# A change to a kernel

A Trainium2 kernel in raw Bass. Each change is traced through the code before it is run; then its result is given, and at the end why.

## The inputs

From the reference program:

~~~python
kernel_name = 'mk_lm_tower_d1_tok_ids1024_r4_8096b7'
~~~

The reference program's inputs, by name, type and shape:

~~~text
x: int32 [32, 128]
L0_tok_emb_W: float32 [256, 64]
L0_tok_emb_b: float32 [256]
L0_tok_Wq: float32 [256, 256]
L0_tok_bq: float32 [256]
L0_tok_Wk: float32 [256, 256]
L0_tok_bk: float32 [256]
L0_tok_Wv: float32 [256, 256]
L0_tok_bv: float32 [256]
L0_tok_Wo: float32 [256, 256]
L0_tok_bo: float32 [256]
L0_attn_Wq: float32 [256, 256]
L0_attn_Wk: float32 [256, 256]
L0_attn_Wv: float32 [256, 256]
L0_attn_Wbeta: float32 [256, 16]
L0_attn_Wg: float32 [256, 256]
L0_attn_Wout: float32 [256, 256]
L0_attn_ln_g: float32 [256]
L0_attn_ln_b: float32 [256]
L0_ffn_gate_w: float32 [32, 256]
L0_ffn_gate_b: float32 [32]
L0_ffn_w1: float32 [32, 257, 1024]
L0_ffn_w2: float32 [32, 1025, 256]
~~~

## The kernel

This version passes the check below. Parts that the changes do not touch are left out, as marked.

~~~python
import concourse.bass as bass
from concourse import mybir
from contextlib import ExitStack
F32 = mybir.dt.float32
I32 = mybir.dt.int32
ALU = mybir.AluOpType
ACT = mybir.ActivationFunctionType
AX = mybir.AxisListType
P = 128
B, T = 32, 128
E, C = 256, 64
H, D = 16, 16
X, HID, TOPK = 32, 1024, 8
KT = E // P
# ... lines 15 to 23 stand in the diff
HT = HID // P
EPS = 1e-5
BIG = 1e30
START = 16
class Chain:
    def __init__(self, eng, sem):
        self.eng, self.sem, self.base, self.k, self.i, self.per, self.first = eng, sem, 0, 0, None, 0, 0
# ... lines 31 to 34 left out
    def link(self, ins):
        self.k += 1
        ins.then_inc(self.sem, 1)
        self.eng.wait_ge(self.sem, self.value())
    def enter(self, i, per, first=0):
        self.base, self.k, self.i, self.per, self.first = self.base + self.k, 0, i, per, first
# ... lines 41 to 43 left out
def tower(nc, a, out):
    with ExitStack() as life:
        sems = {}
        fresh = []
        def sem(name):
            assert name not in sems, name
            sems[name] = life.enter_context(nc.semaphore(name))
            if "chain" not in name:
                fresh.append(sems[name])
            return sems[name]
        def sb(ctx, name, shape, dt=F32, side=None):
            return ctx.enter_context(nc.sbuf_tensor(name, shape, dt, **({"side": side} if side else {})))
        def pb(ctx, name, width):
            return ctx.enter_context(nc.psum_tensor(name, [P, width], F32))
        def start(sp):
            for s in fresh:
# ... lines 60 to 66 stand in the diff
        m["mhalf"] = sb(life, "mhalf", [P, PAIRS])
        for name, shape in (("w_out", [P, KT, E]), ("lng", [P, E]), ("lnb", [P, E]), ("gw", [X, E]), ("gb", [P, 1])):
            m[name] = sb(life, name, shape)
        tables = life.enter_context(ExitStack())
        m["h_tab"] = sb(tables, "h_tab", [P, PAIRS, E], side="right")
        m["g_tab"] = sb(tables, "g_tab", [P, PAIRS, E], side="right")
# ... lines 73 to 88 stand in the diff
            recurrence(nc, a, m, sem, lambda n, s, d=F32: sb(mid, n, s, d), lambda n, w: pb(mid, n, w))
        held.close()
        for name, shape in (("h2", [P, B, E]), ("picked", [P, QUADS, T]), ("merged", [P, KT, X, B]),
                            ("b1_sb", [X, HID]), ("b2_sb", [X, E])):
            m[name] = sb(life, name, shape)
        weights = life.enter_context(ExitStack())
# ... lines 95 to 117 left out
    for _ in range(3):
# ... lines 119 to 123 left out
def token_attention(nc, a, m, sem, sb):
    ident, onehot, h_tab = m["ident"], m["onehot"], m["h_tab"]
# ... lines 126 to 133 left out
    col_head = sb("col_head", [P, GB])
    row_half = sb("row_half", [P, 2])
    ident64 = sb("ident64", [P, C])
    cnt, stats6, same_half = m["cnt"], m["stats6"], m["same_half"]
# ... lines 138 to 148 left out
    with ExitStack() as ctx:
        ps = [ctx.enter_context(nc.psum_tensor(f"s_ps{i}", [P, 512], F32)) for i in range(8)]
        block = ctx.enter_context(nc.Block())
# ... lines 152 to 154 left out
        emb_ok, q_mm, q_ok, k_ok = (sem(n) for n in ("emb_ok", "q_mm", "q_ok", "k_ok"))
# ... lines 156 to 158 left out
        def _(sp):
            m["start"](sp)
            for s in range(2):
                src = a["x"].rearrange("(r s) t -> s r t", s=2)[s]
                sp.dma_start(tok[s * C:(s + 1) * C], src.partition_broadcast(C)).then_inc(ld_x, 16)
            for n, w in enumerate(("L0_tok_Wq", "L0_tok_Wk", "L0_tok_Wv", "L0_tok_Wo")):
                sp.dma_start(w_nat[:, n], a[w].rearrange("(k p) i -> p k i", p=P)).then_inc(ld_w, 16)
        @block.scalar
        def _(act):
# ... lines 168 to 173 left out
            for n in range(4):
                act.wait_ge(w_tp, START + n + 1)
                nc.scalar.copy(w_t[:, n], ps[n][:].rearrange("p (k o) -> p k o", k=KT)).then_inc(w_cp, 1)
# ... lines 177 to 185 left out
        def _(pool):
            pch = Chain(pool, sem("p_chain0"))
# ... lines 188 to 193 left out
            pch.link(nc.gpsimd.memset(m["mhalf"][:], -0.5))
            for s in range(2):
                pch.link(nc.gpsimd.memset(row_half[s * C:(s + 1) * C, s:s + 1], 1.0))
                pch.link(nc.gpsimd.memset(row_half[s * C:(s + 1) * C, 1 - s:2 - s], 0.0))
            pch.link(nc.gpsimd.memset(col_head[:], 1.0))
            pch.link(nc.gpsimd.affine_select(out=col_head[:], in_=col_head[:], compare_op=ALU.is_ge, fill=0.0,
# ... lines 200 to 205 stand in the diff
            nc.gpsimd.tensor_tensor(ident64[:], ident[:, 0:C], ident[:, C:P], ALU.add).then_inc(masks, 1)
        @block.vector
        def _(dve):
            ch = Chain(dve, vch)
            dve.wait_ge(ld_e, START + 96)
            for k in range(KT):
# ... lines 212 to 219 left out
            nc.vector.tensor_scalar(cnt1[:], cnt[:], 1.0, None, ALU.max).then_inc(c1_ok, 1)
            nc.vector.tensor_scalar(absent[:], cnt[:], 1.0, 0.0, ALU.subtract, ALU.min)
            dve.wait_ge(q_mm, START + 1)
# ... lines 223 to 225 left out
            last.then_inc(q_ok, 1)
# ... lines 227 to 232 left out
            last.then_inc(k_ok, 1)
            dve.wait_ge(ln_ok, START + 1)
            ch.link(nc.vector.scalar_tensor_tensor(cnt1[:], absent[:], BIG, cnt1[:], ALU.mult, ALU.add))
            nc.vector.tensor_tensor(log_diag[:], ident64[:].unsqueeze(1).broadcast_to([P, PAIRS, C]),
                                    cnt1[:].unsqueeze(2).broadcast_to([P, PAIRS, C]), ALU.mult).then_inc(c_dg, 1)
            dve.wait_ge(e_tp, START + 1)
            ch.link(nc.vector.tensor_tensor(v_tab[:], ps[5][:, 0:E], bv_b[:], ALU.add))
            half = row_half[:].unsqueeze(1)
# ... lines 241 to 246 left out
        def _(pe):
# ... lines 248 to 282 left out
    with ExitStack() as ctx:
        def sbx(n, s):
            return ctx.enter_context(nc.sbuf_tensor(n, s, F32))
# ... lines 286 to 297 left out
        block = ctx.enter_context(nc.Block())
        def par(name):
            return [sem(f"{name}{i}") for i in range(2)]
        lg_ok, ex_ok, pt_mm, pt_ok, cx_mm, cx_ok, ct_mm, ct_ok, y_mm, y_ok = (
            par(n) for n in ("lg_ok", "ex_ok", "pt_mm", "pt_ok", "cx_mm", "cx_ok", "ct_mm", "ct_ok", "y_mm", "y_ok"))
        sc_ok = par("sc_ok")
        TURNS = PAIRS // 2
        @block.sync
        def _(sp):
            m["start"](sp)
        @block.gpsimd
        def _(pool):
            with nc.gpsimd.Fori(0, TURNS) as i:
                for s in range(2):
                    pool.wait_ge(ex_ok[s], START + i)
                    nc.gpsimd.tensor_tensor(logit[s][:], score[:],
                                            logc[:, bass.ds(2 * i + s, 1)].broadcast_to([P, H, C]), ALU.add)\
                        .then_inc(sc_ok[s], 1)
        @block.vector
        def _(dve):
# ... lines 318 to 357 left out
        def _(act):
# ... lines 359 to 367 left out
            def copy_context(i, s):
                act.wait_ge(ct_mm[s], START + i + 1)
                act.wait_ge(y_mm[s], START + i)
                nc.scalar.copy(cx_t[s][:].rearrange("p k c -> p (k c)"), ps_y[s][:, 0:E]).then_inc(ct_ok[s], 1)
# ... lines 372 to 390 left out
        def _(pe):
# ... lines 392 to 411 left out
            def project(i, s):
                pe.wait_ge(ct_ok[s], START + i + 1)
                for k in range(KT):
                    last = nc.tensor.matmul(ps_y[s][:, E:2 * E], cx_t[s][:, k], w_t[:, 3, k],
                                            start=k == 0, stop=k == KT - 1)
                last.then_inc(y_mm[s], 1)
            def step(t, new=True, old=True):
# ... lines 419 to 423 left out
                if old:
                    for s in range(2):
                        transpose_context(t - 1, s)
                    for s in range(2):
                        project(t - 1, s)
            step(0, old=False)
# ... lines 430 to 460 stand in the diff
    dm = sb("dm", [P, PAIRS])
    mean_row, var_row = sb("mean_row", [P, PAIRS]), sb("var_row", [P, PAIRS])
    ex2 = sb("ex2", [P, PAIRS])
    mean_b = sb("mean_b", [P, PAIRS])
    varb = sb("varb", [P, PAIRS])
    rstd_b = sb("rstd_b", [P, PAIRS])
# ... lines 467 to 469 left out
    with ExitStack() as ctx:
        ps = ctx.enter_context(nc.psum_tensor("st_ps", [P, 2, 512], F32))
        block = ctx.enter_context(nc.Block())
        ld_a, w_ok, sum_mm = (sem(n) for n in ("ld_a", "w_ok", "sum_mm"))
        @block.sync
        def _(sp):
            m["start"](sp)
            for n, w in enumerate(("L0_attn_Wq", "L0_attn_Wk", "L0_attn_Wv", "L0_attn_Wg")):
                sp.dma_start(w_all[:, :, n * E:(n + 1) * E], a[w].rearrange("(k p) o -> p k o", p=P)).then_inc(ld_a, 16)
            sp.dma_start(w_all[:, :, 4 * E:], a["L0_attn_Wbeta"].rearrange("(k p) o -> p k o", p=P)).then_inc(ld_a, 16)
            sp.wait_ge(ld_a, START + 16 * 5)
        @block.vector
        def _(dve):
# ... lines 483 to 486 left out
            nc.vector.tensor_tensor(wm[:, 0], wn[:], mean_r, ALU.mult).then_inc(w_ok, 1)
# ... lines 488 to 492 left out
            nc.vector.tensor_tensor(wm[:, 1], wn[:], ex2[:], ALU.mult).then_inc(w_ok, 1)
# ... lines 494 to 502 left out
        def _(pe):
            for n in range(2):
                pe.wait_ge(w_ok, START + n + 1)
                nc.tensor.matmul(ps[:, n, 0:PAIRS], same_half[:], wm[:, n], start=True, stop=True).then_inc(sum_mm, 1)
    with ExitStack() as ctx:
        def sbx(n, s):
            return ctx.enter_context(nc.sbuf_tensor(n, s, F32))
        x1 = [sbx(f"x1_{i}", [P, E]) for i in range(2)]
        x1_t = [sbx(f"x1_t{i}", [P, KT, P]) for i in range(2)]
        raw = [sbx(f"raw{i}", [P, 2 * E]) for i in range(2)]
        sq = [sbx(f"sq{i}", [P, 2 * H, D]) for i in range(2)]
        norm2 = [sbx(f"norm2_{i}", [P, 2 * H]) for i in range(2)]
        newton = [sbx(f"newton{i}", [P, 2 * H]) for i in range(2)]
# ... lines 516 to 536 stand in the diff
            ch = Chain(dve, sem("v_chain3"))
            def rows(i, s, r):
                h = h_tab[:, bass.ds(r, 1)]
                ch.link(nc.vector.tensor_scalar(h, h, mean_b[:, bass.ds(r, 1)], rstd_b[:, bass.ds(r, 1)],
                                                ALU.subtract, ALU.mult))
                dve.wait_ge(xt_mm[s], START + i)
                nc.vector.tensor_scalar(x1[s][:].unsqueeze(1), h, mean_1[:, bass.ds(r, 1)], rstd_1[:, bass.ds(r, 1)],
# ... lines 544 to 551 stand in the diff
                    .then_inc(vg_free[s], 1)
            def norms(i, s):
                dve.wait_ge(sq_ok[s], START + i + 1)
# ... lines 555 to 566 stand in the diff
                    if new:
                        rows(t, s, 2 * t + s)
                for s in range(2):
# ... lines 570 to 593 stand in the diff
                act.wait_ge(xt_mm[s], START + i + 1)
                act.wait_ge(pj_mm[s], START + i)
                nc.scalar.copy(x1_t[s][:].rearrange("p k c -> p (k c)"), ps_x[s][:, 0:E]).then_inc(xt_ok[s], 1)
            def squares(i, s):
                act.wait_ge(pj_mm[s], START + i + 1)
                act.wait_ge(tb_ok[s], START + i)
                nc.scalar.activation(beta[s][:], ps_x[s][:, E:E + H], ACT.Sigmoid)
# ... lines 601 to 630 stand in the diff
                pe.wait_ge(x_ok[s], START + i + 1)
                pe.wait_ge(sg_ok[s], START + i)
                for k in range(KT):
                    last = nc.tensor.transpose(ps_x[s][:, k * P:(k + 1) * P], x1[s][:, k * P:(k + 1) * P], ident[:])
                last.then_inc(xt_mm[s], 1)
            def project(i, s):
                pe.wait_ge(xt_ok[s], START + i + 1)
                pe.wait_ge(sq_ok[1 - s], START + i + s)
                pe.wait_ge(vg_free[1 - s], START + i + s)
                for dst, lo, n in ((ps_qk[:], 0, 2 * E), (ps_vg[:], 2 * E, 2 * E), (ps_x[s][:, E:E + H], 4 * E, H)):
                    for k in range(KT):
# ... lines 642 to 826 stand in the diff
    eng.dma_start(m["lnb"][:], bcast_rows(a["L0_attn_ln_b"])).then_inc(done, 16)
    eng.dma_start(m["gw"][:], a["L0_ffn_gate_w"]).then_inc(done, 16)
    for j in range(QB):
        eng.dma_start(m["gb"][j * X:(j + 1) * X], a["L0_ffn_gate_b"].unsqueeze(1)).then_inc(done, 16)
def load_quad(eng, m, i):
    eng.dma_start(m["ao"][:].rearrange("p j k t -> p (j k) t"),
                  m["rec_out"][bass.ds(QB * i, QB)].rearrange("b (k p) t -> p (b k) t", p=P)).then_inc(m["o_ld"], 16)
def recurrent_outputs(nc, a, m, sem, sb, replace_tables):
    ident, onehot, h_tab, g_tab, mhalf = m["ident"], m["onehot"], m["h_tab"], m["g_tab"], m["mhalf"]
    h2, picked, merged, rec_out = m["h2"], m["picked"], m["merged"], m["rec_out"]
    w_out, lng, lnb, gw, gb = m["w_out"], m["lng"], m["lnb"], m["gw"], m["gb"]
    gw_t = sb("gw_t", [P, KT, X])
    hot = sb("hot_q", [P, QB, T])
# ... lines 840 to 860 left out
    with ExitStack() as ctx:
        ps_a = ctx.enter_context(nc.psum_tensor("pq_a", [P, QB, E], F32))
# ... lines 863 to 871 left out
        o_ld, o_w, o_st = m["o_ld"], m["o_w"], m["o_st"]
# ... lines 873 to 875 left out
        pch, ch = Chain(nc.gpsimd, sem("p_chain1")), Chain(nc.vector, sem("v_chain5"))
        def sync_program(sp, tail):
            m["start"](sp)
            if tail:
                for h in range(2):
                    load_w1(sp, a, QB, h, m["w1_sb"][1], w1_ld[1])
# ... lines 882 to 888 stand in the diff
            with nc.sync.Fori(1, 3) as i:
                load(i)
            load_bias(sp, a, m, wbias)
            for h in range(2):
                load_w1(sp, a, 0, h, m["w1_sb"][0], w1_ld[0])
            for h in range(2):
# ... lines 895 to 897 left out
        def scalar_head(act):
            act.wait_ge(o_gwt, START + 1)
            nc.scalar.copy(gw_t[:], ps_z[:, 0, 0:KT * X].rearrange("p (k x) -> p k x", k=KT)).then_inc(o_gwt_ok, 1)
            act.wait_ge(hot_zero, START + 1)
        def scalar_program(act, tail):
# ... lines 903 to 910 left out
            def copy_picks(i):
                act.wait_ge(o_pt, START + i + 1)
                nc.scalar.copy(pm_t[:], ps_g[:, 1, 0:P]).then_inc(o_ptok, 1)
            def copy_merged(i):
                act.wait_ge(o_mm, START + i + 1)
                for k in range(KT):
                    ins = nc.scalar.copy(merged[:, k, :, bass.ds(QB * i, QB)],
                                         ps_g[:, 2, k * P:(k + 1) * P].rearrange("p (j x) -> p x j", j=QB))
                ins.then_inc(o_mc, 1)
# ... lines 920 to 923 left out
            def copy_h2(i):
                for h in range(2):
                    act.wait_ge(o_h, START + 2 * i + h + 1)
                    nc.scalar.copy(h2[:, bass.ds(QB * i + 2 * h, 2)], ps_h[:, 2 * h:2 * h + 2]).then_inc(o_hc, 1)
# ... lines 928 to 930 left out
            def entries(i):
                act.wait_ge(o_h, START + 2 * i)
                for s in range(2):
                    rows = slice(s * C, (s + 1) * C)
                    last = nc.scalar.copy(hot[rows, s::2], onehot[rows, bass.ds(2 * i, 2)])
                last.then_inc(o_hot, 1)
                nc.scalar.copy(hq[:], h_tab[:, bass.ds(2 * i, 2)]).then_inc(o_hot, 1)
# ... lines 938 to 963 left out
        def gpsimd_program(pool, tail):
# ... lines 965 to 967 left out
            def scale(i):
# ... lines 969 to 975 left out
            def step(t, new=True, old=True, older=True):
                if new:
                    root(0, t)
                    scale(t)
                if old:
                    root(1, t - 1)
                if older:
                    keep_picks(t - 2)
# ... lines 984 to 1149 left out
        for tail in (False, True):
            if tail:
                replace_tables()
            with nc.Block() as block:
                @block.sync
                def _(sp):
                    sync_program(sp, tail)
                @block.scalar
                def _(act):
                    scalar_program(act, tail)
                @block.gpsimd
                def _(pool):
                    gpsimd_program(pool, tail)
                @block.vector
                def _(dve):
                    vector_program(dve, tail)
                @block.tensor
                def _(pe):
                    tensor_program(pe, tail)
# ... lines 1169 to 1174 left out
def load_w2(eng, a, x, h, dst, done):
    half = slice(h * HT // 2, (h + 1) * HT // 2)
# ... lines 1177 to 1179 left out
def experts(nc, a, m, sem, sb):
    ident, merged, exp_out = m["ident"], m["merged"], m["exp_out"]
    w1, w2, b1, b2, w1_ld, w2_ld = m["w1_sb"], m["w2_sb"], m["b1_sb"], m["b2_sb"], m["w1_ld"], m["w2_ld"]
    mq = [sb(f"mq{s}", [P, KT, QB, B]) for s in range(2)]
    sel = [sb(f"sel{s}", [X, QB, B]) for s in range(2)]
# ... lines 1185 to 1191 left out
        block = ctx.enter_context(nc.Block())
# ... lines 1193 to 1195 left out
        TURNS = X // QB // 2
# ... lines 1197 to 1219 left out
            def store(q):
                sp.wait_ge(eo_ok, START + q + 1)
                sp.dma_start(exp_out[:, bass.ds(QB * q, QB)].rearrange("b x e -> x b e"),
                             eo[:, bass.ds(q, 1)].rearrange("p i e -> p (i e)")).then_inc(eo_st, 16)
# ... lines 1224 to 1310 left out
        def sbx(n, s):
            return ctx.enter_context(nc.sbuf_tensor(n, s, F32))
        oq = sbx("oq", [P, QUADS, E])
        res = [sbx(f"res{s}", [P, QB, E]) for s in range(2)]
        ps_o = [ctx.enter_context(nc.psum_tensor(f"ps_fo{j}", [P, 512], F32)) for j in range(QB)]
        ps_o2 = [ctx.enter_context(nc.psum_tensor(f"ps_go{j}", [P, 512], F32)) for j in range(QB)]
        psx = [ps_o, ps_o2]
        block = ctx.enter_context(nc.Block())
        def par(name):
            return [sem(f"{name}{i}") for i in range(2)]
        f_mm, f_add, f_out = (par(n) for n in ("z_mm", "z_add", "z_out"))
        f_ld = sem("z_ld")
        TURNS = QUADS // 2
        @block.sync
        def _(sp):
            m["start"](sp)
            src = exp_out.rearrange("(q j) x e -> (j x) q e", j=QB)
            for h in range(2):
                quads = slice(h * QUADS // 2, (h + 1) * QUADS // 2)
                sp.dma_start(oq[:, quads], src[:, quads]).then_inc(f_ld, 16)
                sp.wait_ge(f_ld, START + 16 * (h + 1))
# ... lines 1332 to 1343 left out
        def _(dve):
            with nc.vector.Fori(0, TURNS) as i:
                for s in range(2):
                    dve.wait_ge(f_mm[s], START + i + 1)
                    dve.wait_ge(f_out[s], START + 16 * i)
                    for j in range(QB):
                        last = nc.vector.tensor_tensor(res[s][:, bass.ds(j, 1)], psx[s][j][:, 0:E].unsqueeze(1),
                                                       h2[:, bass.ds(2 * QB * i + QB * s + j, 1)], ALU.add)
                    last.then_inc(f_add[s], 1)
# ... lines 1353 to 1381 left out
~~~

## The check

Each version is built for the chip and then run in the instruction-level simulator with its race detector on. The run must end, and the outputs must be finite and agree with the reference within bounds. A version can fail by a data race, a semaphore race, a deadlock, NaN or inf, wrong values, a read of memory that it has not written, or a refusal by the build. The simulator fills memory that was never written with NaN and refuses most reads of bytes that still belong to an earlier tile.

## Change 1, to the kernel above

~~~diff
--- before.py
+++ after.py
@@ -15,9 +15,6 @@
 PAIRS = B // 2
 HP = H // 2
 GB = P // H
-GROUPS = B // GB
-ROWS = D
-RT = ROWS * T
 QB = P // X
 QUADS = B // QB
 NPROJ = 4 * E + H
@@ -60,7 +57,6 @@
                 sp.sem_inc(s, START)
             fresh.clear()
         m = {"start": start}
-        m["rec_in"] = nc.dram_tensor("rec_in", [B, 4, E, T], F32, kind="Internal").ap()
         m["rec_out"] = nc.dram_tensor("rec_out", [B, E, T], F32, kind="Internal").ap()
         m["exp_out"] = nc.dram_tensor("exp_out", [B, X, E], F32, kind="Internal").ap()
         m["ident"] = sb(life, "ident", [P, P])
@@ -73,16 +69,13 @@
         m["onehot"] = sb(tables, "onehot", [P, PAIRS, T], side="right")
         m["ao"] = sb(tables, "ao", [P, QB, KT, T], side="right")
         m["gq"] = sb(tables, "gq", [P, 2, E], side="right")
-        m["osb"] = sb(tables, "osb", [P, RT], side="right")
+        m["sel"] = sb(tables, "sel", [P, 4, 32], side="right")
         for name, shape in (("cnt", [P, PAIRS]), ("stats6", [P, PAIRS, 6]), ("same_half", [P, P])):
             m[name] = sb(tables, name, shape, side="right")
         with ExitStack() as front:
             token_attention(nc, a, m, sem, lambda n, s, d=F32: sb(front, n, s, d))
         held = life.enter_context(ExitStack())
-        m["inp"] = sb(held, "inp", [P, 2, 4, RT])
-        m["feat"] = [sb(held, f"feat{i}", [P, 2, 4, KT, T]) for i in range(2)]
-        m["upd"] = [sb(held, f"upd{i}", [P, RT]) for i in range(2)]
-        m["prod"] = sb(held, "prod", [P, RT])
+        m["tab"] = sb(held, "tab", [P, PAIRS, 4, E])
         with ExitStack() as front:
             recurrent_inputs(nc, a, m, sem, lambda n, s, d=F32: sb(front, n, s, d))
         with ExitStack() as mid:
@@ -200,6 +193,9 @@
                                              base=0, pattern=[[-D, GB]], channel_multiplier=1))
             pch.link(nc.gpsimd.affine_select(out=col_head[:], in_=col_head[:], compare_op=ALU.is_ge, fill=0.0,
                                              base=D - 1, pattern=[[D, GB]], channel_multiplier=-1))
+            pch.link(nc.gpsimd.memset(m["sel"][:], 0.0))
+            for q in range(4):
+                pch.link(nc.gpsimd.tensor_copy(m["sel"][:, q].rearrange("p (h q) -> p h q", q=4)[:, :, q], col_head[:]))
             pch.link(nc.gpsimd.memset(same_half[:], 0.0))
             for s in range(2):
                 pch.link(nc.gpsimd.memset(same_half[s * C:(s + 1) * C, s * C:(s + 1) * C], 1.0))
@@ -430,31 +426,15 @@
             with nc.tensor.Fori(1, TURNS) as t:
                 step(t)
             step(TURNS, new=False)
-CHUNKS = [(0, False)] + [c for d in range(1, D // 2) for c in ((d, False), (d, True))] + [(D // 2, False)]
-N = len(CHUNKS)
-NF = D // 2 + 1
-def shift(c):
-    d, mirrored = CHUNKS[c]
-    return D - d if mirrored else d
-def pieces(s):
-    return [(0, D - s, s)] + ([(D - s, D, s - D)] if s else [])
-def part(m, g, j, lo, hi):
-    return m["inp"][:, bass.ds(g % 2, 1), j, lo * T:hi * T].rearrange("p o n -> p (o n)")
-def multiply_updates(nc, m, g, c):
-    for lo, hi, off in pieces(shift(c)):
-        last = nc.gpsimd.tensor_tensor(m["upd"][c % 2][:, lo * T:hi * T], part(m, g, 3, lo, hi),
-                                       part(m, g, 1, lo + off, hi + off), ALU.mult)
-    last.then_inc(m["upd_ok"], 1)
-def multiply_factors(nc, m, g, f):
-    rows = D if f < D // 2 else D // 2
-    for lo, hi, off in pieces(f):
-        if lo < rows:
-            last = nc.vector.tensor_tensor(m["prod"][:, lo * T:hi * T], part(m, g, 2, lo, hi),
-                                           part(m, g, 1, lo + off, hi + off), ALU.mult)
-    last.then_inc(m["prod_ok"], 1)
+UN = 8
+UNITS = PAIRS * UN
+TV = 2 * PAIRS
+HB = E // KT // D
+IB = 4
+UT = 2 * IB * T
 def recurrent_inputs(nc, a, m, sem, sb):
-    ident, onehot, h_tab, g_tab, mhalf = m["ident"], m["onehot"], m["h_tab"], m["g_tab"], m["mhalf"]
-    cnt, stats6, same_half, rec_in = m["cnt"], m["stats6"], m["same_half"], m["rec_in"]
+    ident, h_tab, g_tab = m["ident"], m["h_tab"], m["g_tab"]
+    cnt, stats6, same_half, tab = m["cnt"], m["stats6"], m["same_half"], m["tab"]
     w_all = sb("w_all", [P, KT, NPROJ])
     wn = sb("wn", [P, PAIRS])
     wm = sb("wm", [P, 2, PAIRS])
@@ -516,21 +496,15 @@
         rnorm = [sbx(f"rnorm{i}", [P, 2 * H]) for i in range(2)]
         beta = [sbx(f"beta{i}", [P, H]) for i in range(2)]
         sig = [sbx(f"sig{i}", [P, E]) for i in range(2)]
-        tab = [sbx(f"tab{i}", [P, 4, E]) for i in range(2)]
-        hot = [sbx(f"hot{i}", [P, T]) for i in range(2)]
-        feat = m["feat"]
         ps_x = [ctx.enter_context(nc.psum_tensor(f"ps_x{i}", [P, 512], F32)) for i in range(2)]
         ps_qk = ctx.enter_context(nc.psum_tensor("ps_qk", [P, 2 * E], F32))
         ps_vg = ctx.enter_context(nc.psum_tensor("ps_vg", [P, 2 * E], F32))
-        ps_f = ctx.enter_context(nc.psum_tensor("ps_f", [P, 2, 4, KT, T], F32))
         block = ctx.enter_context(nc.Block())
         def par(name):
             return [sem(f"{name}{i}") for i in range(2)]
-        x_ok, xt_mm, xt_ok, pj_mm, sq_ok, sg_ok, tb_ok, hot_ok, f_mm, f_ok, f_st = (
-            par(n) for n in ("x_ok", "xt_mm", "xt_ok", "pj_mm", "sq_ok", "sg_ok", "tb_ok", "hot_ok",
-                             "f_mm", "f_ok", "f_st"))
-        vg_free, ld_g = par("vg_free"), sem("ld_g")
-        m["f_st"], m["ld_g"], m["upd_ok"], m["prod_ok"] = f_st, ld_g, sem("upd_ok"), sem("prod_ok")
+        x_ok, xt_mm, xt_ok, pj_mm, sq_ok, sg_ok, tb_ok = (
+            par(n) for n in ("x_ok", "xt_mm", "xt_ok", "pj_mm", "sq_ok", "sg_ok", "tb_ok"))
+        vg_free = par("vg_free")
         TURNS = PAIRS // 2
         @block.vector
         def _(dve):
@@ -544,8 +518,7 @@
                                         ALU.subtract, ALU.mult).then_inc(x_ok[s], 1)
             def values(i, s, r):
                 dve.wait_ge(sg_ok[s], START + i + 1)
-                dve.wait_ge(f_mm[s], START + i)
-                nc.vector.tensor_tensor(tab[s][:, 3].rearrange("p (h d) -> p h d", d=D),
+                nc.vector.tensor_tensor(tab[:, bass.ds(r, 1), 3].rearrange("p o (h d) -> p (o h) d", d=D),
                                         ps_vg[:, 0:E].rearrange("p (h d) -> p h d", d=D),
                                         beta[s][:].unsqueeze(2).broadcast_to([P, H, D]), ALU.mult)
                 nc.vector.tensor_tensor(g_tab[:, bass.ds(r, 1)], ps_vg[:, E:].unsqueeze(1), sig[s][:].unsqueeze(1), ALU.mult)\
@@ -555,12 +528,13 @@
                 ch.link(nc.vector.reduce_sum(norm2[s][:], sq[s][:], AX.X))
                 ch.link(nc.vector.tensor_scalar(norm2[s][:], norm2[s][:], 1e-24, None, ALU.max))
                 inverse_root(nc, ch, norm2[s][:], rnorm[s][:], newton[s][:])
-            def table(i, s):
-                ch.link(nc.vector.tensor_tensor(tab[s][:, 0:2].rearrange("p j (h d) -> p (j h) d", d=D),
-                                                raw[s][:].rearrange("p (h d) -> p h d", d=D),
-                                                rnorm[s][:].unsqueeze(2).broadcast_to([P, 2 * H, D]), ALU.mult))
-                nc.vector.tensor_tensor(tab[s][:, 2].rearrange("p (h d) -> p h d", d=D),
-                                        tab[s][:, 1].rearrange("p (h d) -> p h d", d=D),
+            def table(i, s, r):
+                ch.link(nc.vector.tensor_tensor(
+                    tab[:, bass.ds(r, 1), 0:2].rearrange("p o j (h d) -> p (o j h) d", d=D),
+                    raw[s][:].rearrange("p (h d) -> p h d", d=D),
+                    rnorm[s][:].unsqueeze(2).broadcast_to([P, 2 * H, D]), ALU.mult))
+                nc.vector.tensor_tensor(tab[:, bass.ds(r, 1), 2].rearrange("p o (h d) -> p (o h) d", d=D),
+                                        tab[:, bass.ds(r, 1), 1].rearrange("p o (h d) -> p (o h) d", d=D),
                                         beta[s][:].unsqueeze(2).broadcast_to([P, H, D]), ALU.mult).then_inc(tb_ok[s], 1)
             def step(t, new=True, old=True):
                 for s in range(2):
@@ -570,24 +544,13 @@
                     if old:
                         values(t - 1, s, 2 * (t - 1) + s)
                         norms(t - 1, s)
-                        table(t - 1, s)
+                        table(t - 1, s, 2 * (t - 1) + s)
             step(0, old=False)
             with nc.vector.Fori(1, TURNS) as t:
                 ch.enter(t, 2 * (1 + 13 + 1), 1)
                 step(t)
             ch.leave(TURNS)
             step(TURNS, new=False)
-            dve.wait_ge(ld_g, START + 64)
-            multiply_factors(nc, m, 0, 0)
-        @block.gpsimd
-        def _(pool):
-            with nc.gpsimd.Fori(0, TURNS) as i:
-                for s in range(2):
-                    pool.wait_ge(f_mm[s], START + i)
-                    nc.gpsimd.tensor_copy(hot[s][:].unsqueeze(1), onehot[:, bass.ds(2 * i + s, 1)]).then_inc(hot_ok[s], 1)
-            pool.wait_ge(ld_g, START + 64)
-            for c in range(2):
-                multiply_updates(nc, m, 0, c)
         @block.scalar
         def _(act):
             def copy_rows(i, s):
@@ -601,30 +564,16 @@
                 nc.scalar.activation(sig[s][:], ps_vg[:, E:], ACT.Sigmoid).then_inc(sg_ok[s], 1)
                 nc.scalar.copy(raw[s][:], ps_qk[:])
                 nc.scalar.square(sq[s][:], ps_qk[:].rearrange("p (h d) -> p h d", d=D)).then_inc(sq_ok[s], 1)
-            def copy_features(i, s):
-                act.wait_ge(f_mm[s], START + i + 1)
-                act.wait_ge(f_st[s], START + 32 * i)
-                for q in range(2):
-                    ins = nc.scalar.copy(feat[s][:, q], ps_f[:, q])
-                ins.then_inc(f_ok[s], 1)
-            def step(t, new=True, old=True, older=True):
-                if old:
-                    squares(t - 1, 0)
-                if older:
-                    copy_features(t - 2, 1)
-                if new:
-                    copy_rows(t, 0)
-                if old:
-                    squares(t - 1, 1)
-                    copy_features(t - 1, 0)
-                if new:
-                    copy_rows(t, 1)
-            step(0, old=False, older=False)
-            step(1, older=False)
-            with nc.scalar.Fori(2, TURNS) as t:
+            def step(t, new=True, old=True):
+                for s in range(2):
+                    if old:
+                        squares(t - 1, s)
+                    if new:
+                        copy_rows(t, s)
+            step(0, old=False)
+            with nc.scalar.Fori(1, TURNS) as t:
                 step(t)
             step(TURNS, new=False)
-            step(TURNS + 1, new=False, old=False)
         @block.tensor
         def _(pe):
             def transpose_rows(i, s):
@@ -642,185 +591,258 @@
                         last = nc.tensor.matmul(dst, x1_t[s][:, k], w_all[:, k, lo:lo + n],
                                                 start=k == 0, stop=k == KT - 1)
                 last.then_inc(pj_mm[s], 1)
-            def to_positions(i, s):
-                pe.wait_ge(tb_ok[s], START + i + 1)
-                pe.wait_ge(hot_ok[s], START + i + 1)
-                pe.wait_ge(f_ok[1 - s], START + i + s)
-                for j in range(4):
-                    for k in range(KT):
-                        for q in range(2):
-                            rows = slice(q * C, (q + 1) * C)
-                            last = nc.tensor.matmul(ps_f[:, q, j, k], tab[s][rows, j, k * P:(k + 1) * P],
-                                                    hot[s][rows], start=True, stop=True)
-                last.then_inc(f_mm[s], 1)
-            def step(t, new=True, old=True, older=True):
-                if old:
-                    project(t - 1, 0)
-                if older:
-                    to_positions(t - 2, 1)
-                if new:
-                    transpose_rows(t, 0)
-                if old:
-                    project(t - 1, 1)
-                    to_positions(t - 1, 0)
-                if new:
-                    transpose_rows(t, 1)
-            step(0, old=False, older=False)
-            step(1, older=False)
-            with nc.tensor.Fori(2, TURNS) as t:
+            def step(t, new=True, old=True):
+                for s in range(2):
+                    if old:
+                        project(t - 1, s)
+                    if new:
+                        transpose_rows(t, s)
+            step(0, old=False)
+            with nc.tensor.Fori(1, TURNS) as t:
                 step(t)
             step(TURNS, new=False)
-            step(TURNS + 1, new=False, old=False)
         @block.sync
         def _(sp):
             m["start"](sp)
-            dst = rec_in.rearrange("b j (k p) t -> b p (j k) t", p=P)
-            def store(i):
-                for s in range(2):
-                    sp.wait_ge(f_ok[s], START + i + 1)
-                    for q in range(2):
-                        sp.dma_start(dst[bass.ds(4 * i + 2 * s + q, 1)].rearrange("b p n t -> (b p) n t"),
-                                     feat[s][:, q].rearrange("p j k t -> p (j k) t")).then_inc(f_st[s], 16)
-            own = GB // 4
-            with nc.sync.Fori(0, own) as i:
-                store(i)
-            with nc.sync.Fori(own, own + 4) as i:
-                store(i)
-                for s in range(2):
-                    sp.wait_ge(f_st[s], START + 32 * own)
-                load_group(sp, m, 0, 0, i - own, ld_g)
-            with nc.sync.Fori(own + 4, TURNS) as i:
-                store(i)
-def load_group(eng, m, g, par, j, done):
-    src = m["rec_in"].rearrange("(g b) j (h i) t -> g j b h (i t)", b=GB, h=H)
-    eng.dma_start(m["inp"][:, bass.ds(par, 1), bass.ds(j, 1)].rearrange("p o u n -> p (o u n)"),
-                  src[bass.ds(g, 1), bass.ds(j, 1)].rearrange("g j b h n -> (g j b) h n")).then_inc(done, 16)
+class Unit:
+    def __init__(self, i, n):
+        while n >= 2 * UN:
+            i, n = i + 1, n - 2 * UN
+        while n < 0:
+            i, n = i - 1, n + 2 * UN
+        self.i, self.n = i, n
+        self.u = 2 * UN * i + n
+        self.pair, self.s = 2 * i + n // UN, n // UN
+        self.v = 4 * i + n // 4
+        self.k, self.block = n // 4 % 2, n % 4
+        self.first = n % UN == 0
 def recurrence(nc, a, m, sem, sb, pb):
-    ident, rec_in, rec_out = m["ident"], m["rec_in"], m["rec_out"]
-    inp, osb, ld_g, f_st = m["inp"], m["osb"], m["ld_g"], m["f_st"]
-    upd, prod, upd_ok, prod_ok = m["upd"], m["prod"], m["upd_ok"], m["prod_ok"]
-    state = [sb(f"state{i}", [P, RT]) for i in range(3)]
-    read = [sb(f"read{i}", [P, RT]) for i in range(2)]
-    ps_a = pb("ps_a", RT)
-    ps_o = pb("ps_o", RT)
+    ident, onehot, tab, sel, rec_out = m["ident"], m["onehot"], m["tab"], m["sel"], m["rec_out"]
+    xtab = [sb(f"xtab{i}", [P, D, P]) for i in range(2)]
+    utab = [sb(f"utab{i}", [P, D, P]) for i in range(2)]
+    hot = [sb(f"hot{i}", [P, T]) for i in range(2)]
+    q_st = [sb(f"q_st{i}", [P, E]) for i in range(2)]
+    q_pos = [sb(f"q_pos{i}", [P, 2, KT, T]) for i in range(2)]
+    fac = [sb(f"fac{i}", [P, UT]) for i in range(2)]
+    state = [sb(f"state{i}", [P, UT]) for i in range(4)]
+    read = [sb(f"read{i}", [P, 2, IB, T]) for i in range(2)]
+    osb = [sb(f"osb{i}", [P, 2, T]) for i in range(2)]
+    ps_x = pb("ps_xf", UT)
+    ps_u = [pb(f"ps_up{i}", UT) for i in range(2)]
+    ps_o = pb("ps_o", 512)
+    ps_k = pb("ps_k", E)
+    TURNS = PAIRS // 2
     with ExitStack() as ctx:
         block = ctx.enter_context(nc.Block())
-        upd_free, fac_ok, read_ok, read_free, o_ok, o_st = (
-            sem(n) for n in ("upd_free", "fac_ok", "read_ok", "read_free", "rec_ok", "rec_st"))
-        a_zero, o_w, o_ld = sem("a_zero"), sem("o_w"), sem("o_ld")
+        (k_ok, st_ok, q_mm, q_ok, x_mm, u_mm, a_ok, t_dve, t_pool, sc_ok, rd_ok, sm_ok, oe_ok) = (
+            sem(n) for n in ("rk_ok", "rst_ok", "rq_mm", "rq_ok", "rx_mm", "ru_mm", "ra_ok", "rt_dve", "rt_pool",
+                             "rsc_ok", "rrd_ok", "rsm_ok", "roe_ok"))
+        o_st = [sem(f"rec_st{k}") for k in range(KT)]
+        o_w, o_ld = sem("o_w"), sem("o_ld")
         m["o_st"], m["o_w"], m["o_ld"] = o_st, o_w, o_ld
         @block.sync
         def _(sp):
             m["start"](sp)
-            for s in range(2):
-                sp.wait_ge(f_st[s], START + 32 * (PAIRS // 2))
-            with nc.sync.Fori(1, GROUPS) as g:
-                sp.wait_ge(ld_g, START + 64 * g)
-                sp.wait_ge(read_ok, START + (g - 1) * N)
-                sp.wait_ge(upd_ok, START + (g - 1) * N)
-                for j in range(4):
-                    load_group(sp, m, g, g % 2, j, ld_g)
-                sp.wait_ge(o_ok, START + g)
-                sp.dma_start(rec_out.rearrange("(g b) (h i) t -> g (b h) (i t)", b=GB, h=H)[bass.ds(g - 1, 1)]
-                             .rearrange("g p n -> (g p) n"), osb[:]).then_inc(o_st, 16)
+            dst = rec_out.rearrange("(r b) (k m i) t -> r k i m b t", b=2, k=KT, i=IB)
+            def store(i, w):
+                v = 4 * i + w
+                sp.wait_ge(oe_ok, START + v + 1)
+                for ii in range(IB):
+                    sp.dma_start(dst[bass.ds(2 * i + w // 2, 1), w % 2, ii].rearrange("o m b t -> (o m) b t"),
+                                 osb[w % 2][32 * ii:32 * ii + 32]).then_inc(o_st[w % 2], 16)
             load_output_constants(sp, a, m, o_w)
+            for w in range(4):
+                store(0, w)
+            for k in range(KT):
+                sp.wait_ge(o_st[k], START + 64 * 2)
             load_quad(sp, m, 0)
-            sp.wait_ge(o_ok, START + GROUPS)
-            sp.dma_start(rec_out.rearrange("(g b) (h i) t -> g (b h) (i t)", b=GB, h=H)[GROUPS - 1], osb[:])\
-                .then_inc(o_st, 16)
+            with nc.sync.Fori(1, TURNS) as i:
+                for w in range(4):
+                    store(i, w)
         @block.gpsimd
         def _(pool):
-            def updates(g, c):
-                pool.wait_ge(upd_free, START + g * N + c + 1)
-                multiply_updates(nc, m, g, c)
-            for c in range(2, N):
-                updates(0, c)
-            with nc.gpsimd.Fori(1, GROUPS) as g:
-                pool.wait_ge(ld_g, START + g * 64 + 64)
-                for c in range(N):
-                    updates(g, c)
+            def readout(i, n):
+                x = Unit(i, n)
+                pool.wait_ge(sc_ok, START + x.u + 1)
+                pool.wait_ge(sm_ok, START + x.u - 1)
+                if x.first:
+                    pool.wait_ge(q_ok, START + x.pair + 1)
+                nc.gpsimd.tensor_tensor(read[n % 2][:], state[n % 4][:].rearrange("p (b i t) -> p b i t", b=2, i=IB),
+                                        q_pos[x.s][:, :, x.k].unsqueeze(2).broadcast_to([P, 2, IB, T]), ALU.mult)\
+                    .then_inc(rd_ok, 1)
+            def late_updates(i, n):
+                x = Unit(i, n)
+                pool.wait_ge(u_mm, START + x.u - 4)
+                k_feat = tab[:, bass.ds(x.pair, 1), 1, x.k * P:(x.k + 1) * P].rearrange("p o c -> p (o c)")
+                out, feat = table_views(m, utab, x, 1, 1)
+                nc.gpsimd.tensor_tensor(out, feat, k_feat.rearrange("p (h j) -> p h j", j=D).unsqueeze(1)
+                                        .broadcast_to([P, D // 2, HB, D]), ALU.mult).then_inc(t_pool, 1)
+            def turn(i, last=False):
+                for n in range(2 * UN):
+                    readout(i, n)
+                    if n % 4 == 3 and not (last and n == 2 * UN - 1):
+                        late_updates(i, n + 1)
+            late_updates(0, 0)
+            with nc.gpsimd.Fori(0, TURNS - 1) as i:
+                turn(i)
+            turn(TURNS - 1, last=True)
         @block.scalar
         def _(act):
-            def copy_out(g):
-                act.wait_ge(read_free, START + g * N + N + 2)
-                act.wait_ge(o_st, START + g * 16)
-                nc.scalar.copy(osb[:], ps_o[:]).then_inc(o_ok, 1)
-            act.wait_ge(a_zero, START + 1)
-            def factors(g, which):
-                for f in which:
-                    act.wait_ge(prod_ok, START + g * NF + f + 1)
-                    act.wait_ge(upd_free, START + g * N + sum(d < f for d, _ in CHUNKS) + 2)
-                    rows = D if f < D // 2 else D // 2
-                    nc.scalar.activation(ps_a[:, 0:rows * T].rearrange("p (i t) -> p i t", t=T)[:, :, 1:],
-                                         prod[:, 0:rows * T].rearrange("p (i t) -> p i t", t=T)[:, :, 1:],
-                                         ACT.Copy, bias=1.0, scale=-1.0).then_inc(fac_ok, 1)
-            factors(0, range(NF))
-            with nc.scalar.Fori(1, GROUPS) as g:
-                factors(g, [0])
-                copy_out(g - 1)
-                factors(g, range(1, NF))
-            copy_out(GROUPS - 1)
+            def statics(i, n):
+                x = Unit(i, n)
+                act.wait_ge(u_mm, START + x.u - UN)
+                act.wait_ge(x_mm, START + x.u - UN)
+                act.wait_ge(q_mm, START + x.pair - 1)
+                nc.scalar.copy(hot[x.s][:].unsqueeze(1), onehot[:, bass.ds(x.pair, 1)])
+                nc.scalar.copy(q_st[x.s][:].unsqueeze(1), tab[:, bass.ds(x.pair, 1), 0]).then_inc(st_ok, 1)
+            def queries(i, n):
+                x = Unit(i, n)
+                act.wait_ge(q_mm, START + x.pair + 1)
+                act.wait_ge(rd_ok, START + x.u - UN)
+                nc.scalar.copy(q_pos[x.s][:], ps_x[:].rearrange("p (b w) -> p b w", b=2)[:, :, 0:KT * T]
+                               .rearrange("p b (k t) -> p b k t", k=KT)).then_inc(q_ok, 1)
+            def factors(i, n):
+                x = Unit(i, n)
+                act.wait_ge(x_mm, START + x.u + 1)
+                act.wait_ge(sc_ok, START + x.u - 1)
+                nc.scalar.activation(fac[n % 2][:].rearrange("p (n t) -> p n t", t=T)[:, :, 1:],
+                                     ps_x[:].rearrange("p (n t) -> p n t", t=T)[:, :, 1:],
+                                     ACT.Copy, bias=1.0, scale=-1.0).then_inc(a_ok, 1)
+            def outputs(i, n):
+                x = Unit(i, n)
+                act.wait_ge(sm_ok, START + 4 * x.v + 4)
+                if not (isinstance(x.v, int) and x.v < 2):
+                    act.wait_ge(o_st[x.k], START + 64 * x.pair)
+                nc.scalar.copy(osb[x.k][:], ps_o[:, x.k * 256:(x.k + 1) * 256].rearrange("p (b t) -> p b t", b=2))\
+                    .then_inc(oe_ok, 1)
+            def turn(i, first=False, last=False):
+                for n in range(2 * UN):
+                    if n % UN == 1 and not (last and n > UN):
+                        statics(i, n - 1 + UN)
+                    if not (last and n == 2 * UN - 1):
+                        if n % UN == UN - 1:
+                            queries(i, n + 1)
+                        factors(i, n + 1)
+                    if n % 4 == 1 and not (first and n == 1):
+                        outputs(i, n - 5)
+            statics(0, 0)
+            queries(0, 0)
+            factors(0, 0)
+            turn(0, first=True)
+            with nc.scalar.Fori(1, TURNS - 1) as i:
+                turn(i)
+            turn(TURNS - 1, last=True)
+            outputs(TURNS - 1, 2 * UN - 4)
         @block.vector
         def _(dve):
             ch = Chain(dve, sem("v_chain4"))
-            ch.link(nc.vector.memset(ps_a[:].rearrange("p (i t) -> p i t", t=T)[:, :, 0], 0.0))
-            dve.sem_inc(upd_free, 2)
-            dve.sem_inc(a_zero, 1)
-            def products(g, f):
-                dve.wait_ge(fac_ok, START + g * NF + f)
-                multiply_factors(nc, m, g, f)
-            def state_of(c):
-                return state[1 if c == N - 1 else c % 3]
-            def scan(g, c):
-                d, mirrored = CHUNKS[c]
-                if not mirrored:
-                    dve.wait_ge(fac_ok, START + g * NF + d + 1)
-                dve.wait_ge(upd_ok, START + g * N + c + 1)
-                dve.wait_ge(read_ok, START + g * N + (c - 1 if c in (1, N - 1) else c - 2))
-                if mirrored:
-                    runs = [(d, D, 0), (0, d, D - d)]
-                elif d == D // 2:
-                    runs = [(0, d, 0), (d, D, 0)]
-                else:
-                    runs = [(0, D, 0)]
-                for lo, hi, f0 in runs:
-                    ins = nc.vector.tensor_tensor_scan(state_of(c)[:, lo * T:hi * T],
-                                                       ps_a[:, f0 * T:(f0 + hi - lo) * T],
-                                                       upd[c % 2][:, lo * T:hi * T], 0.0, ALU.mult, ALU.add)
-                ins.then_inc(upd_free, 1)
-            def readout(g, c):
-                dve.wait_ge(upd_free, START + g * N + c + 3)
-                dve.wait_ge(read_free, START + g * N + c + 1)
-                for lo, hi, off in pieces(shift(c)):
-                    ins = nc.vector.tensor_tensor(read[c % 2][:, lo * T:hi * T], state_of(c)[:, lo * T:hi * T],
-                                                  part(m, g, 0, lo + off, hi + off), ALU.mult)
-                ins.then_inc(read_ok, 1)
-            def group(g, next_group=True):
-                for c, (d, mirrored) in enumerate(CHUNKS):
-                    if d < D // 2 and CHUNKS[c + 1][0] != d:
-                        products(g, d + 1)
-                    scan(g, c)
-                    if c:
-                        readout(g, c - 1)
-                if next_group:
-                    dve.wait_ge(ld_g, START + g * 64 + 128)
-                    products(g + 1, 0)
-                readout(g, N - 1)
-            with nc.vector.Fori(0, GROUPS - 1) as g:
-                group(g)
-            group(GROUPS - 1, next_group=False)
+            def tables(i, n, piece):
+                x = Unit(i, n)
+                which, half = ((0, 0), (1, 0), (0, 1))[piece]
+                dve.wait_ge(k_ok, START + x.pair + 1)
+                dve.wait_ge(u_mm if which else x_mm, START + x.u - 4)
+                out, feat = table_views(m, utab if which else xtab, x, which, half)
+                nc.vector.tensor_tensor(out, feat, ps_k[:, x.k * P:(x.k + 1) * P]
+                                        .rearrange("p (h j) -> p h j", j=D).unsqueeze(1)
+                                        .broadcast_to([P, D // 2, HB, D]), ALU.mult).then_inc(t_dve, 1)
+            def scan(i, n):
+                x = Unit(i, n)
+                dve.wait_ge(a_ok, START + x.u + 1)
+                dve.wait_ge(u_mm, START + x.u + 1)
+                dve.wait_ge(rd_ok, START + x.u - 3)
+                nc.vector.tensor_tensor_scan(state[n % 4][:], fac[n % 2][:], ps_u[n % 2][:], 0.0, ALU.mult, ALU.add)\
+                    .then_inc(sc_ok, 1)
+            def turn(i, last=False):
+                for n in range(2 * UN):
+                    scan(i, n)
+                    if n % 4 < 3 and not (last and n >= 2 * UN - 4):
+                        tables(i, n - n % 4 + 4, n % 4)
+            for f in fac:
+                ch.link(nc.vector.memset(f[:].rearrange("p (n t) -> p n t", t=T)[:, :, 0], 0.0))
+            for piece in range(3):
+                tables(0, 0, piece)
+            with nc.vector.Fori(0, TURNS - 1) as i:
+                turn(i)
+            turn(TURNS - 1, last=True)
         @block.tensor
         def _(pe):
-            pe.sem_inc(read_free, 2)
-            with nc.tensor.Fori(0, GROUPS) as g:
-                pe.wait_ge(o_ok, START + g)
-                for c in range(N):
-                    pe.wait_ge(read_ok, START + g * N + c + 1)
-                    for n in range(4):
-                        last = nc.tensor.matmul(ps_o[:, n * 512:(n + 1) * 512], ident[:],
-                                                read[c % 2][:, n * 512:(n + 1) * 512],
-                                                start=c == 0, stop=c == N - 1)
-                    last.then_inc(read_free, 1)
+            def keys(i, n):
+                x = Unit(i, n)
+                pe.wait_ge(t_dve, START + 3 * x.v)
+                nc.tensor.matmul(ps_k[:], ident[:],
+                                 tab[:, bass.ds(x.pair, 1), 1].rearrange("p o c -> p (o c)"),
+                                 start=True, stop=True).then_inc(k_ok, 1)
+            def expand(dst, col, stationary, pos):
+                last = None
+                for b in range(2):
+                    rows = slice(b * C, (b + 1) * C)
+                    last = nc.tensor.matmul(dst[:, b * 512 + col * T:b * 512 + (col + 1) * T], stationary[rows],
+                                            pos[rows], start=True, stop=True)
+                return last
+            def queries(i, n):
+                x = Unit(i, n)
+                pe.wait_ge(st_ok, START + x.pair + 1)
+                pe.wait_ge(a_ok, START + x.u)
+                for k in range(KT):
+                    last = expand(ps_x, k, q_st[x.s][:, k * P:(k + 1) * P], hot[x.s])
+                last.then_inc(q_mm, 1)
+            def updates(i, n):
+                x = Unit(i, n)
+                if x.block == 0:
+                    pe.wait_ge(t_dve, START + 3 * x.v + 2)
+                if x.block == 2:
+                    pe.wait_ge(t_pool, START + x.v + 1)
+                pe.wait_ge(sc_ok, START + x.u - 1)
+                for ii in range(IB):
+                    last = expand(ps_u[n % 2], ii, utab[x.k][:, IB * x.block + ii], hot[x.s])
+                last.then_inc(u_mm, 1)
+            def factors(i, n):
+                x = Unit(i, n)
+                if x.block % 2 == 0:
+                    pe.wait_ge(t_dve, START + 3 * x.v + (3 if x.block else 1))
+                if x.first:
+                    pe.wait_ge(q_ok, START + x.pair + 1)
+                else:
+                    pe.wait_ge(a_ok, START + x.u)
+                for ii in range(IB):
+                    last = expand(ps_x, ii, xtab[x.k][:, IB * x.block + ii], hot[x.s])
+                last.then_inc(x_mm, 1)
+            def sums(i, n):
+                x = Unit(i, n)
+                pe.wait_ge(rd_ok, START + x.u + 1)
+                if x.block == 0:
+                    pe.wait_ge(oe_ok, START + x.v)
+                for ii in range(IB):
+                    last = nc.tensor.matmul(ps_o[32 * ii:32 * ii + 32, x.k * 256:(x.k + 1) * 256], sel[:, x.block],
+                                            read[n % 2][:, :, ii], start=x.block == 0, stop=x.block == IB - 1,
+                                            skip_group_check=True)
+                last.then_inc(sm_ok, 1)
+            def turn(i, first=False, last=False):
+                for n in range(2 * UN):
+                    if not (last and n == 2 * UN - 1):
+                        if n % UN == UN - 1:
+                            queries(i, n + 1)
+                        updates(i, n + 1)
+                        factors(i, n + 1)
+                    if n % UN == 3 and not (last and n > UN):
+                        keys(i, n - 3 + UN)
+                    if not (first and n < 2):
+                        sums(i, n - 2)
+            keys(0, 0)
+            queries(0, 0)
+            updates(0, 0)
+            factors(0, 0)
+            turn(0, first=True)
+            with nc.tensor.Fori(1, TURNS - 1) as i:
+                turn(i)
+            turn(TURNS - 1, last=True)
+            for n in range(2 * UN - 2, 2 * UN):
+                sums(TURNS - 1, n)
+def table_views(m, dst, x, which, half):
+    rows = slice(half * D // 2, (half + 1) * D // 2)
+    feat = m["tab"][:, bass.ds(x.pair, 1), 2 + which, x.k * P:(x.k + 1) * P].rearrange("p o (h i) -> p i (o h)", i=D)
+    return (dst[x.k][:, rows].rearrange("p i (h j) -> p i h j", j=D),
+            feat[:, rows].unsqueeze(3).broadcast_to([P, D // 2, HB, D]))
 def load_output_constants(eng, a, m, done):
     eng.dma_start(m["w_out"][:], a["L0_attn_Wout"].rearrange("(k p) o -> p k o", p=P)).then_inc(done, 16)
     eng.dma_start(m["lng"][:], bcast_rows(a["L0_attn_ln_g"])).then_inc(done, 16)
@@ -882,7 +904,8 @@
                 for h in range(2):
                     load_w2(sp, a, QB, h, m["w2_sb"][1], w2_ld[1])
                 return
-            sp.wait_ge(o_st, START + 16 * GROUPS)
+            for k in range(KT):
+                sp.wait_ge(o_st[k], START + 64 * PAIRS)
             def load(i):
                 sp.wait_ge(o_at, START + i)
                 load_quad(sp, m, i)
~~~

### Trace

1. Hunks in order.
- Constants: GROUPS, ROWS and RT go; later UN=8, UNITS=128, TV=32, HB=8, IB=4, UT=1024 arrive.
- `rec_in` goes.
- `m["osb"]` (8 KiB, right side) goes; `m["sel"]` [P,4,32] arrives. `inp`, `feat`, `upd`, `prod` go; `tab` [P,16,4,256] arrives in `held`.
- token_attention: Pool memset and four copies fill `sel`.
- recurrent_inputs: ring `tab[s]` becomes `tab[:, r]`; Pool program, `to_positions`, `copy_features`, stores and the f_* and hot_ok semaphores go.
- recurrence rewritten: xtab, utab, hot, q_st, q_pos, fac, state, read, osb; ps_x (2 banks), ps_u (2x2), ps_o (1), ps_k (half).
- `o_st` becomes two semaphores; the output phase waits for both.

2. Space. `held` falls from 64+16+16+8=104 KiB to 64 KiB. `mid` was 24+16=40 KiB and is now 16+16+1+2+4+8+16+8+2=73 KiB. The sum is 137 against 144, and the right side shrinks too. The PSUM tensors hold 4+8+2+1=15 KiB of data and take all 8 banks, and each matmul piece stays inside one bank. Semaphores: 18 removed, 15 added besides the chain. No refusal for space.

3. `sel`. The two affine_selects give col_head[p,h]=1 for p//16==h. The copy writes sel[p,q,4h+q]=col_head[p,h], both [P,8], each linked; the memset precedes them. It is allocated before token_attention and stays in `tables`. Written before read.

4. recurrent_inputs after removals. Is `tab` reuse guarded? Each r from 0 to 15 has its own slot, so `f_mm` has nothing to protect. `raw`, `beta` and `sig` are still guarded by `act.wait_ge(tb_ok[s], START + i)`. The order project(t-1,s), transpose(t,s) on PE and squares, copy_rows on ACT is the old order without the extra calls. Chain links per step remain 2*(1+13+1), since `table` still links once. The read of slot 1 in `table` follows the linked write. The merged `(o j h)` has o of size 1, so its stride does not matter. `onehot` and `mhalf` are no longer unpacked; whether lines 467-502 name them is left out.

5. Algebra. Partition is (h j), 8x16. xtab[i] holds tab2_i*k_j, utab[i] holds tab3_i*k_j. `expand` multiplies rows 0-63 into bank b=0 and rows 64-127 into bank b=1, giving layout (b ii t). `fac` is 1 minus the product for t>0 and 0 at t=0, so the scan restarts at each of the 8 runs. The readout multiplies by q_j. Sums put unit (k, block) into partition 32*ii+4h+block. The store's `(k m i)` index is 128k+4(4h+block)+ii = 16(8k+h)+4*block+ii, the right feature.

6. Operand legality. tensor_tensor uses [P,8,8,16] and [P,2,4,128], three free dims, as the Trainium skill's note on DVE's three 3-D patterns allows. The DVE table multiply has one PSUM input (ps_k); the scan has one (ps_u). Pool touches only SBUF. Do different row tiles of `expand` share a bank? The PSUM page of the Trainium skill warns of that; b=0 goes only to the first bank and b=1 only to the second, so no. Sums outputs start at 0/32/64/96. Out [32,256] against moving [128,2,128] has equal element counts.

7. ps_x. PE factors(u) waits a_ok>=u; queries(u) waits a_ok>=u; the first factors of a pair waits q_ok>=pair+1. ACT reads only after x_mm or q_mm. Closed.

8. Rings. ps_u[n%2]: updates waits sc_ok>=u-1, so scan u-2 is done. fac: ACT waits sc_ok>=u-1. state[n%4]: scan waits rd_ok>=u-3. read[n%2]: Pool waits sm_ok>=u-1. q_pos: rd_ok>=u-8. hot and q_st: u_mm, x_mm>=u-8 and q_mm>=pair-1. Exact for prior users u-2, u-2, u-4, u-2 and pair-2.

9. Tables. Set v reuses xtab/utab[k] of v-2, whose last unit is 4v-5; the wait u-4=4v-4 covers it. PE waits t_dve at 3v+2 (utab low half), 3v+1 and 3v+3 (xtab), t_pool at v+1. ps_k rewrite waits t_dve>=3v. The fac memsets are linked before tables(0,0,0), which PE, then x_mm, then ACT follow, so column 0 is ordered.

10. ps_o. Both k halves share a bank. Could ACT read one half while PE writes the other? Sums at block 0 waits oe_ok>=v, after output v-1; ACT waits sm_ok>=4v+4. No collision. `start` at block 0 clears the bits of the whole bank in the quadrants it writes, when neither half is still accumulating; data stays.

11. Deadlock, first trip. ACT statics, then PE queries, ACT copy, DVE tables after k_ok=1, PE updates(0), factors(0), ACT a_ok=1, scan(0). Turn 3: PE updates(4) needs t_dve>=5 and sc_ok>=3; DVE supplies tables piece 1 after scan(1). keys(8) needs 6, after scan(2). Turn 5: PE sums(3) precedes nothing ACT owes, since ACT issued factors(6) first; outputs(0) waits sm_ok>=4 and is met. Turn 6: sums(4) needs oe_ok>=1, met. Turn 7: PE queries(8) needs a_ok>=8, issued by ACT in turn 6, and st_ok>=2 from turn 1. Middle turn i=3, n=0: sums(3,-2) is Unit(2,14), parity 0, block 2, k=1. Last: scans end at 127, PE adds sums 14 and 15, ACT outputs v=31 at sm_ok 128. Closed.

12. Stores. Four DMAs of 16 per v on o_st[k]; ACT waits 64*pair, exactly all issued for that k. load_quad(0) waits 128 on each, pairs 0 and 1. The final wait 64*16 matches.

13. Do the last stores outlive `osb`? The last `store` is not waited for inside the block, and `osb` now lies in `mid`, closed afterwards. It sits about 71 KiB above the end of `tab`, at roughly 141-143 KiB of the left side. h2, picked, merged, b1 and b2 take 49 KiB from the end of the constants and do not reach it. Sync loads of expert weights come after the o_st waits. Whether scratch of lines 840-860 reaches it is left out, as is the size of the weights. This is a possible race, not shown.

14. Weighing. Every ring, bank and count printed closes. The riskiest new access is the ACT read of `ps_o` in a bank shared by both halves, closed by `pe.wait_ge(oe_ok, START + x.v)`. The residual doubt is the in-flight last store from `osb`, which would be a data race. The forecast is a pass.

Verdict before the run: it passes the check (chance of passing: 70 in 100).

### Result

The version passed the check. It also gave the right result on a Trainium2 chip.

## Why change 1 passed

A near version failed with a data race:

~~~text
PsumBankConflict: PSUM bank conflict (core 0): PE WRITE(ps_k) and the earlier DVE READ(ps_k) both use PSUM bank 7, partitions 0-31, and nothing orders them: the earlier instruction is DVE instruction #504 and engine PE is only synchronized with DVE instructions through #501.
Prior Instruction I-2073 : DVE TensorTensor out=[dt.float32@xtab1_set+1024:[[2048, 128], [1, 1024]]] in=[dt.float32@tab_set:R[DVE_tmp_2078][[16384, 128], [1, 8], [16, 8], [0, 16]], dt.float32@ps_k_set+128:[[512, 128], [0, 8], [1, 128]]] op=AluOpType.mult  update:S[rt_dve]++1
[cut]
~~~

From that version to this one (the hunks that bear on the fault; 4 others are left out):

~~~diff
--- before.py
+++ after.py
@@ -631,11 +631,12 @@
     ps_u = [pb(f"ps_up{i}", UT) for i in range(2)]
     ps_o = pb("ps_o", 512)
-    ps_k = pb("ps_k", 512)
+    ps_k = pb("ps_k", E)
     TURNS = PAIRS // 2
     with ExitStack() as ctx:
         block = ctx.enter_context(nc.Block())
-        (k_ok, st_ok, q_mm, q_ok, x_mm, u_mm, a_ok, t_dve, t_pool, sc_ok, rd_ok, sm_ok, oe_ok, o_st) = (
+        (k_ok, st_ok, q_mm, q_ok, x_mm, u_mm, a_ok, t_dve, t_pool, sc_ok, rd_ok, sm_ok, oe_ok) = (
             sem(n) for n in ("rk_ok", "rst_ok", "rq_mm", "rq_ok", "rx_mm", "ru_mm", "ra_ok", "rt_dve", "rt_pool",
-                             "rsc_ok", "rrd_ok", "rsm_ok", "roe_ok", "rec_st"))
+                             "rsc_ok", "rrd_ok", "rsm_ok", "roe_ok"))
+        o_st = [sem(f"rec_st{k}") for k in range(KT)]
         o_w, o_ld = sem("o_w"), sem("o_ld")
         m["o_st"], m["o_w"], m["o_ld"] = o_st, o_w, o_ld
@@ -741,5 +743,5 @@
                 dve.wait_ge(u_mm if which else x_mm, START + x.u - 4)
                 out, feat = table_views(m, utab if which else xtab, x, which, half)
-                nc.vector.tensor_tensor(out, feat, ps_k[:, x.s * E + x.k * P:x.s * E + (x.k + 1) * P]
+                nc.vector.tensor_tensor(out, feat, ps_k[:, x.k * P:(x.k + 1) * P]
                                         .rearrange("p (h j) -> p h j", j=D).unsqueeze(1)
                                         .broadcast_to([P, D // 2, HB, D]), ALU.mult).then_inc(t_dve, 1)
@@ -767,6 +769,6 @@
             def keys(i, n):
                 x = Unit(i, n)
-                pe.wait_ge(t_dve, START + 3 * (x.v - 2))
-                nc.tensor.matmul(ps_k[:, x.s * E:(x.s + 1) * E], ident[:],
+                pe.wait_ge(t_dve, START + 3 * x.v)
+                nc.tensor.matmul(ps_k[:], ident[:],
                                  tab[:, bass.ds(x.pair, 1), 1].rearrange("p o c -> p (o c)"),
                                  start=True, stop=True).then_inc(k_ok, 1)
@@ -810,5 +812,5 @@
                 pe.wait_ge(rd_ok, START + x.u + 1)
                 if x.block == 0:
-                    pe.wait_ge(oe_ok, START + x.v - 1)
+                    pe.wait_ge(oe_ok, START + x.v)
                 for ii in range(IB):
                     last = nc.tensor.matmul(ps_o[32 * ii:32 * ii + 32, x.k * 256:(x.k + 1) * 256], sel[:, x.block],
@@ -823,6 +825,6 @@
                         updates(i, n + 1)
                         factors(i, n + 1)
-                    if n % UN == 2 and not (last and n > UN):
-                        keys(i, n - 2 + UN)
+                    if n % UN == 3 and not (last and n > UN):
+                        keys(i, n - 3 + UN)
                     if not (first and n < 2):
                         sums(i, n - 2)
~~~

The tightest place is `ps_k`, which lies in one PSUM bank. PE rewrites it with the next pair's keys, and must not do so while DVE's `tables` still read the current pair's. `pe.wait_ge(t_dve, START + 3 * x.v)` keeps this right. Each set adds 3 to `t_dve`, so `keys` for v=2 waits for 6, which covers both sets of pair 0. `k_ok` orders the later reads.

The near version kept two column halves, `x.s * E`, in that bank and waited only `3 * (x.v - 2)`: 0 for v=2. That protects the same columns, not the bank. Its message names PE's write of `ps_k` and the DVE read at `ps_k_set+128` (s=0, k=1) with output `xtab1_set+1024`, which is piece 2 of such a set. PE was ordered only through #501. DVE order is scan(1), piece 1, scan(2), piece 2, so #501 is likely scan(1), known to PE through `sc_ok`, and #504 is piece 2.

The PSUM page of the Trainium skill gives the rule, and the message enforces it: two engines must be ordered per bank and quadrant, even on disjoint columns. `ps_o` had the same shape; its wait went from `x.v - 1` to `x.v`. That pair's failure is not run.

The trace in hindsight. The forecast was right. Step 9 decided it with "ps_k rewrite waits t_dve>=3v", and step 10 did the same for `ps_o`. Step 14 ranks `ps_o` riskiest; the near run failed first at `ps_k`. Step 4 leaves uses of `onehot` and `mhalf` open on left-out lines; the build and the pass settle that. Step 13 leaves the last `osb` store open on left-out allocations. The pass shows that the race detector found nothing there; the printed lines still do not show the layout.

To carry over. When two engines share a PSUM tile split into column halves, check that each write waits for every other engine's access to the whole bank and quadrant, not only to the half being reused.
